# Sparse graph-attention kernel: step order and semaphore waits in the VectorE decode of packed adjacency codes

A Trainium2 kernel in raw Bass, reviewed for correctness before it was run.

## The reference

~~~python
import numpy as np
import jax
import jax.numpy as jnp
def _softmax(x, axis=-1):
    return jax.nn.softmax(x, axis=axis)
def _gelu(x):
    return jax.nn.gelu(x, approximate=True)
def _silu(x):
    return jax.nn.silu(x)
def _sigmoid(x):
    return jax.nn.sigmoid(x)
def _layernorm(x, axis=-1, eps=1e-05):
    m = jnp.mean(x, axis=axis, keepdims=True)
    v = jnp.var(x, axis=axis, keepdims=True)
    return (x - m) / jnp.sqrt(v + eps)
def _scatter_add(tgt, idx, src, axis=0):
    return tgt.at[idx].add(src)
def _segment_sum(src, seg, n):
    return jax.ops.segment_sum(src, seg, n)
kernel_name = 'mk_adj_preln_d1_adj_r2_a7cd4d'
def setup_inputs(seed: int=0):
    np.random.seed(seed)
    _w = jnp.asarray
    def _rec_inputs():
        import jax
        import jax.numpy as jnp
        _gk = jax.random.key(seed)
        x = -9.806e-05 + 1 * jax.random.normal(jax.random.fold_in(_gk, 1), (8192, 128), jnp.float32)
        _a = jax.random.bernoulli(jax.random.fold_in(_gk, 2), 0.000488281, (8192, 8192))
        _a = jnp.logical_or(_a, jnp.eye(8192, dtype=bool))
        _af = _a.astype(jnp.float32)
        adj = _af
        return (x, adj)
    x, adj = _rec_inputs()
    def _L0_gnn_setup():
        import jax, jax.numpy as jnp
        import numpy as np
        N, F_IN, HEADS, F_OUT = (2048, 128, 4, 32)
        DENSITY = 0.05
        key = jax.random.key(seed)
        k_x, k_adj, k_w, k_as, k_ad, k_b = jax.random.split(key, 6)
        x = jax.random.normal(k_x, (N, F_IN), dtype=jnp.float32)
        adj = (jax.random.uniform(k_adj, (N, N)) < DENSITY).astype(jnp.float32)
        adj = jnp.maximum(adj, jnp.eye(N, dtype=jnp.float32))
        weight = jax.random.normal(k_w, (HEADS * F_OUT, F_IN), dtype=jnp.float32) * 0.1
        att_src = jax.random.normal(k_as, (1, HEADS, F_OUT), dtype=jnp.float32) * 0.1
        att_dst = jax.random.normal(k_ad, (1, HEADS, F_OUT), dtype=jnp.float32) * 0.1
        bias = jax.random.normal(k_b, (HEADS * F_OUT,), dtype=jnp.float32) * 0.1
        return {'x': x, 'adj_matrix': adj, 'weight': weight, 'att_src': att_src, 'att_dst': att_dst, 'bias': bias}
    _L0_gnn_all = _L0_gnn_setup()
    _L0_gnn_in = {k: v for k, v in _L0_gnn_all.items() if k in ('weight', 'att_src', 'att_dst', 'bias')}
    del _L0_gnn_all
    return {'x': x, 'adj': adj, 'L0_gnn_weight': _L0_gnn_in['weight'], 'L0_gnn_att_src': _L0_gnn_in['att_src'], 'L0_gnn_att_dst': _L0_gnn_in['att_dst'], 'L0_gnn_bias': _L0_gnn_in['bias']}
def reference(x, adj, L0_gnn_weight, L0_gnn_att_src, L0_gnn_att_dst, L0_gnn_bias):
    import jax
    import jax.numpy as jnp
    def _L0_gnn_ref(x, adj_matrix, weight, att_src, att_dst, bias):
        import jax, jax.numpy as jnp
        import numpy as np
        N, F_IN, HEADS, F_OUT = (2048, 128, 4, 32)
        DENSITY = 0.05
        n = x.shape[0]
        heads = att_src.shape[1]
        f_out = weight.shape[0] // heads
        h_prime = (x @ weight.T).reshape(n, heads, f_out)
        alpha_src = jnp.sum(h_prime * att_src, axis=-1)
        alpha_dst = jnp.sum(h_prime * att_dst, axis=-1)
        C = alpha_src[None, :, :] + alpha_dst[:, None, :]
        adj_t = adj_matrix.T[..., None]
        tau = adj_t * jnp.exp(jnp.maximum(0.2 * C, C))
        tau_sum = jnp.sum(tau, axis=1, keepdims=True)
        att_weights = tau / tau_sum
        z = jnp.einsum('mnh,nhf->mhf', adj_t * att_weights, h_prime)
        return z.reshape(n, heads * f_out) + bias
    h = jnp.maximum(_layernorm(x, axis=-1), 0.0)
    x = x + _L0_gnn_ref(h, adj, L0_gnn_weight, L0_gnn_att_src, L0_gnn_att_dst, L0_gnn_bias)
    return x
_drawn_inputs = setup_inputs
def setup_inputs(seed=0):
    import zlib
    import numpy as np
    out = dict(_drawn_inputs(seed))
    spreads = {}
    factors = {}
    for name, (base, spread) in spreads.items():
        noise = np.random.default_rng([zlib.crc32(name.encode()), seed]).standard_normal(out[name].shape)
        drawn = base * np.exp(spread * noise) if base else spread * noise
        out[name] = jnp.asarray(drawn.astype(out[name].dtype))
    for name, factor in factors.items():
        out[name] = (out[name] * factor).astype(out[name].dtype)
    return out
~~~

## The kernel before

This version failed with a data race:

~~~text
RaceCondition: Single-core race (core 0)
READ(top_at) without proper synchronization with prior op WRITE(top_at) which is DVE instruction #319, but this READ is only synchronized with DVE instructions through #318.
Prior Instruction I-2394 : DVE MaxIndex wait:S[decode]>=8 out=[dt.uint32@top_at_set+24:[[32, 128], [1, 8]]] in=[dt.float32@top_code_set+24:[[32, 128], [1, 8]], dt.float32@codes_left_set:[[512, 128], [1, 512]]]  update:S[decode]++1
Current Instruction I-2396 : DVE TensorScalarPtr out=[dt.float32@src_base_set:[[32, 128], [1, 32]]] in=[dt.uint32@top_at_set:[[32, 128], [1, 32]], 16, -126] op0=AluOpType.mult reverse0=False op1=AluOpType.add reverse1=False apply_transpose=False is_tensor_scalar_addr=False is_scalar_tensor_tensor=False is_tensor_tensor_scan=False negate_second_output=False  update:S[decode]++1
~~~

~~~python
from contextlib import ExitStack
import concourse.bass as bass
from concourse import mybir
F32 = mybir.dt.float32
BF16 = mybir.dt.bfloat16
U32 = mybir.dt.uint32
I32 = mybir.dt.int32
ALU = mybir.AluOpType
ACT = mybir.ActivationFunctionType
AX_X = mybir.AxisListType.X
P = 128
HEADS = 4
EPS = 1e-5
SLOPE = 0.2
PACK = 16
GPT = P // PACK
TOP = 8
SLOTS = 2 * TOP
BITS = 3
BLOCKS = 6
EDGES = BLOCKS * P
PAIR = 2
BIAS_EXP = 127
MANTISSA = 23
class Steps:
    def __init__(self, sem, total, q):
        self.sem, self.total, self.base, self.n = sem, total, q * total, 0
    def mark(self, instruction):
        instruction.then_inc(self.sem, 1)
        self.n += 1
        return self.n
    def wait(self, engine, n=None):
        engine.wait_ge(self.sem, self.base + (self.n if n is None else n))
def const_layout(n_codes):
    widths = [("before", P), ("edge", EDGES), ("slot", SLOTS), ("edge_of", BLOCKS), ("pack", GPT)]
    at, cols = 0, {}
    for name, w in widths:
        cols[name] = (at, at + w)
        at += w
    return cols, at
def gat_kernel(nc, x, adj, weight, att_src, att_dst, bias, eye, consts, masks, out, force_dense=False):
    N, F = x.shape
    T = N // P
    PAIRS = T // PAIR
    FO = F // HEADS
    HC = FO + 1
    VAL = HEADS * HC
    ROW = VAL + HEADS
    EXT = F + 2 * HEADS
    CODES = N // PACK
    PG = 4
    GROUPS = T // PG
    RING = 8
    CHUNKS = RING // PAIR
    CT = T // CHUNKS
    NB = PAIR * BLOCKS
    C_OFF = SLOTS
    C_DST = C_OFF + 1
    C_HOT = C_DST + HEADS
    LW = C_HOT + P
    DC = 8
    DCHUNKS = T // DC
    assert CODES == 512 and LW * 3 <= 512
    cols, n_const = const_layout(CODES)
    table = nc.dram_tensor("node_table", (N, ROW), F32, kind="Internal").ap()
    with ExitStack() as ctx:
        def sb(name, shape, dt=F32):
            return ctx.enter_context(nc.sbuf_tensor(name, shape, dt))
        def psum(name, shape, dt=F32):
            return ctx.enter_context(nc.psum_tensor(name, shape, dt))
        def sem(name):
            return ctx.enter_context(nc.semaphore(name))
        ring = sb("ring", [P, RING, CT, PAIR * P])
        x_all = sb("x_all", [P, T, F])
        const_sb = sb("const_sb", [P, n_const])
        mask_sb = sb("mask_sb", [P, 2], U32)
        pack_w = sb("pack_w", [P, GPT], BF16)
        att_col = sb("att_col", [P, 2])
        alpha_dst = sb("alpha_dst", [P, T, HEADS])
        codes_left = sb("codes_left", [P, CODES])
        top_code = sb("top_code", [P, PAIR, SLOTS])
        top_at = sb("top_at", [P, PAIR, SLOTS], U32)
        src_base = sb("src_base", [P, PAIR, SLOTS])
        bit = sb("bit", [P, BITS, PAIR, SLOTS])
        rest = sb("rest", [P, BITS, PAIR, SLOTS])
        bit_at = sb("bit_at", [P, BITS, PAIR, SLOTS], U32)
        cand_raw = sb("cand_raw", [P, BITS, PAIR, SLOTS])
        cand = sb("cand", [P, PAIR, BITS, SLOTS])
        cand_left = sb("cand_left", [P, PAIR, BITS, SLOTS])
        is_src = sb("is_src", [P, PAIR, SLOTS])
        degree = sb("degree", [P, PAIR])
        lists = sb("lists", [P, 2, PAIR, LW])
        edge_end = sb("edge_end", [P, PAIR])
        over_slots = sb("over_slots", [P, PAIR])
        over_bits = sb("over_bits", [P, PAIR, SLOTS])
        over_edges = sb("over_edges", [P, PAIR])
        of_target = sb("of_target", [P, PAIR, EDGES])
        edge_rows = sb("edge_rows", [P, 2, NB, LW])
        place = sb("place", [P, NB])
        place_hot = sb("place_hot", [P, NB, SLOTS])
        src_next = sb("src_next", [P, NB])
        no_edge = sb("no_edge", [P, NB])
        is_edge = sb("is_edge", [P, 2, NB])
        src_idx = sb("src_idx", [P, 2, NB], U32)
        gathered = sb("gathered", [P, 2, NB, ROW])
        logit = sb("logit", [P, NB, HEADS])
        tau = sb("tau", [P, NB, HEADS])
        rden = sb("rden", [P, PAIR, HEADS])
        z_out = sb("z_out", [P, PAIR, F])
        over = sb("over", [P, 4])
        over_any = sb("over_any", [P, 1])
        flag = sb("flag", [P, 1], I32)
        stats = edge_rows[:, 0, 0:3, :].rearrange("p a b -> p (a b)")[:, 0:T * 6].rearrange("p (t s) -> p t s", s=6)
        moments = edge_rows[:, 0, 3, 0:2 * T].rearrange("p (t s) -> p t s", s=2)
        rstd = edge_rows[:, 0, 4, 0:T]
        var_eps = edge_rows[:, 0, 5, 0:T]
        rstd_sq = edge_rows[:, 0, 6, 0:T]
        x_norm = of_target[:, :, 0:PG * P].rearrange("p u (a f) -> p u a f", f=F)
        spare = edge_rows[:, 1].rearrange("p a b -> p (a b)")
        h_T = spare[:, 0:2 * PG * P].rearrange("p (u n) -> p u n", u=2)
        w_sb = spare[:, 1024:1024 + F]
        w_ext = spare[:, 1152:1152 + EXT]
        att_block = spare[:, 1288:1288 + 2 * HEADS]
        bias_sb = spare[:, 1296:1296 + F]
        ident = lists[:, 0, 0, C_HOT:LW]
        ones = of_target[:, 0, 0:P]
        table_rows = gathered[:, :, 0:PG, :]
        ring_flat = ring[:, :, :, :].rearrange("p a b c -> p (a b c)")
        at = [0]
        def carve(*shape):
            n = 1
            for s in shape:
                n *= s
            ap = ring_flat[:, at[0]:at[0] + n]
            at[0] += n
            names = "abcd"[:len(shape)]
            if len(shape) == 1:
                return ap
            return ap.rearrange(f"p ({' '.join(names)}) -> p {' '.join(names)}", **dict(zip(names, shape)))
        d_adj = carve(2, DC, P)
        d_src = carve(2, DC, ROW)
        d_diag = carve(HEADS, P)
        d_dst = carve(HEADS, P)
        d_tau = carve(DC, HEADS, P)
        d_tau_flat = d_tau.rearrange("p a b c -> p (a b c)")
        d_acc = carve(VAL)
        d_rden = carve(HEADS)
        d_z = carve(F)
        ps_codes = psum("ps_codes", [P, 2, PAIR, CODES])
        ps_edge = psum("ps_edge", [P, 2, 512])
        ps_sum = psum("ps_sum", [P, 512])
        ps_misc = psum("ps_misc", [P, 512])
        def edge_view(ap):
            return ap[:, :, 0:3 * LW].rearrange("p k (b c) -> p k b c", c=LW)
        names = """consts_in att_zeroed att_ready pack_ready ones_ready projection_ready projection_kept
            moments_ready root_ready root_done rstd_ready normed turned relued projected rows_kept rows_in0 rows_in1
            gather_zeroed over_zeroed
            ring_free packed codes_free top_found decode degree_ready offset_done lists_done
            first_found of_target_ready edges_spread edges_kept
            place_steps idx_ready idx_used gathered0 gathered1 logit_added logit_ready tau_ready tau_masked weighted summed
            rden_ready z_scaled z_ready z_stored
            over_ready over_summed flag_ready
            d_adj0 d_adj1 d_src0 d_src1 d_diag_ready d_dst_done d_dst_kept d_logit d_exp d_tau_ready d_product d_added
            d_rden_ready d_z_scaled d_z_ready d_z_stored""".split()
        S = {n: sem(n) for n in names}
        ring_in = [sem(f"ring_in{k}") for k in range(RING)]
        ring_used = [sem(f"ring_used{k}") for k in range(RING)]
        N_CONST_DMAS = 12
        block = ctx.enter_context(nc.Block())
        before = const_sb[:, cols["before"][0]:cols["before"][1]]
        edge_no = const_sb[:, cols["edge"][0]:cols["edge"][1]]
        slot_no = const_sb[:, cols["slot"][0]:cols["slot"][1]]
        edge_of = const_sb[:, cols["edge_of"][0]:cols["edge_of"][1]]
        pack_f = const_sb[:, cols["pack"][0]:cols["pack"][1]]
        def lagged(i, u, lag):
            n = u - lag
            return i + n // 2, n % 2
        def slots(engine, slot, first, last, even_from, even_to):
            for s in range(first, even_from):
                slot(s // 2, s % 2, s)
            with engine.Fori(even_from // 2, even_to // 2) as i:
                for u in range(2):
                    slot(i, u, None)
            for s in range(even_to, last):
                slot(s // 2, s % 2, s)
        @block.sync
        def _(sp):
            for u in range(2):
                for b in range(PAIR):
                    sp.dma_start(lists[:, u, b, C_HOT:LW], eye).then_inc(S["consts_in"], 16)
            sp.dma_start(const_sb[:, :], consts).then_inc(S["consts_in"], 16)
            sp.dma_start(mask_sb[:, :], masks).then_inc(S["consts_in"], 16)
            sp.dma_start(w_sb, weight).then_inc(S["consts_in"], 16)
            sp.dma_start(att_col[:, 0:1], att_src.rearrange("a h f -> (h f) a")).then_inc(S["consts_in"], 16)
            sp.dma_start(att_col[:, 1:2], att_dst.rearrange("a h f -> (h f) a")).then_inc(S["consts_in"], 16)
            sp.dma_start(bias_sb, bias.rearrange("(a f) -> a f", a=1).to_broadcast([P, F])
                         ).then_inc(S["consts_in"], 16)
            for half in range(2):
                rows = slice(half * T // 2, (half + 1) * T // 2)
                sp.dma_start(x_all[:, rows, :], x.rearrange("(t p) f -> p t f", p=P)[:, rows, :]
                             ).then_inc(S["consts_in"], 16)
            with sp.Fori(0, PAIRS // 2) as i:
                for k in range(RING):
                    u, c = k // CHUNKS, k % CHUNKS
                    sp.wait_ge(ring_used[k], i + 1)
                    sp.dma_start(ring[:, k], adj[c * CT * P:(c + 1) * CT * P, bass.ds((2 * i + u) * PAIR * P, PAIR * P)]
                                 .rearrange("(t p) m -> p t m", p=P)).then_inc(ring_in[k], 16)
            sp.wait_ge(S["z_stored"], 16 * PAIRS)
            sp.wait_ge(S["flag_ready"], 1)
            with sp.If(sp.value_load(flag[0:1, 0:1], min_val=0, max_val=P * 4) > 0):
                with sp.Fori(0, T) as m:
                    for c in range(DCHUNKS):
                        sp.wait_ge(S["d_product"], m * DCHUNKS + (c if c > 1 else 1))
                        sp.dma_start(d_adj[:, c % 2], adj[c * DC * P:(c + 1) * DC * P, bass.ds(m * P, P)]
                                     .rearrange("(t p) m -> p t m", p=P)).then_inc(S[f"d_adj{c % 2}"], 16)
                        sp.dma_start(d_src[:, c % 2], table[c * DC * P:(c + 1) * DC * P, :]
                                     .rearrange("(t p) c -> p t c", p=P)).then_inc(S[f"d_src{c % 2}"], 16)
                    sp.wait_ge(S["d_z_ready"], m + 1)
                    sp.dma_start(out[bass.ds(m * P, P), :], d_z).then_inc(S["d_z_stored"], 16)
                sp.wait_ge(S["d_z_stored"], 16 * T)
        @block.gpsimd
        def _(pool):
            for k in range(RING):
                pool.sem_inc(ring_used[k], 1)
            pool.wait_ge(S["normed"], GROUPS)
            nc.gpsimd.tensor_tensor(x_all[:, :, :], x_all[:, :, :],
                                    bias_sb.unsqueeze(1).to_broadcast([P, T, F]), ALU.add
                                    ).then_inc(S["gather_zeroed"], 1)
            pool.wait_ge(S["rows_in0"], 16 * GROUPS // 2)
            pool.wait_ge(S["rows_in1"], 16 * GROUPS // 2)
            nc.gpsimd.memset(gathered[:, :, :, :], 0.0).then_inc(S["gather_zeroed"], 1)
            pool.wait_ge(S["gather_zeroed"], 2)
            with pool.Fori(0, PAIRS // 2) as i:
                for u in range(2):
                    q = 2 * i + u
                    pool.wait_ge(S["idx_ready"], q + 1)
                    pool.wait_ge(S["summed"], q + 1)
                    for b in range(NB):
                        pool.indirect_dma_start(gathered[:, u, b, :], None, table[:, :],
                                                bass.IndirectOffsetOnAxis(src_idx[:, u, b:b + 1], 0),
                                                bounds_check=N - 1, oob_is_err=False
                                                ).then_inc(S[f"gathered{u}"], 16)
        @block.tensor
        def _(pe):
            pe.sem_inc(S["summed"], 2)
            pe.sem_inc(S["d_product"], 1)
            pe.wait_ge(S["consts_in"], 16 * N_CONST_DMAS)
            pe.wait_ge(S["att_ready"], 1)
            pe.transpose(ps_misc[:, 0:F], w_sb, ident)
            pe.matmul(ps_misc[:, F:EXT], w_sb, att_block, start=True, stop=True
                      ).then_inc(S["projection_ready"], 1)
            turned_at = [ps_sum, ps_misc]
            def turn(g, u):
                pe.wait_ge(S["normed"], g + 1)
                pe.wait_ge(S["relued"], g + 1)
                for a in range(PG):
                    last = pe.transpose(turned_at[u][:, a * P:(a + 1) * P], x_norm[:, u, a, :], ident)
                last.then_inc(S["turned"], 1)
            def project(g, u):
                pe.wait_ge(S["relued"], g + 3)
                pe.wait_ge(S["rows_kept"], g + 1)
                for a in range(PG):
                    last = pe.matmul(ps_edge[:, a // 2, (a % 2) * EXT:(a % 2 + 1) * EXT], h_T[:, u, a * P:(a + 1) * P],
                                     w_ext, start=True, stop=True)
                last.then_inc(S["projected"], 1)
            pe.wait_ge(S["projection_kept"], 1)
            turn(0, 0)
            with pe.Fori(0, GROUPS // 2 - 1) as i:
                turn(2 * i + 1, 1)
                project(2 * i, 0)
                turn(2 * i + 2, 0)
                project(2 * i + 1, 1)
            turn(GROUPS - 1, 1)
            project(GROUPS - 2, 0)
            project(GROUPS - 1, 1)
            pe.wait_ge(S["rows_kept"], GROUPS + 1)
            def pack(i, u, c):
                q = 2 * i + u
                if c == 0:
                    pe.wait_ge(S["codes_free"], q + 1)
                k = u * CHUNKS + c
                pe.wait_ge(ring_in[k], 16 * i + 16)
                halves = ring[:, k].rearrange("p t m -> p (t m)").bitcast(BF16).rearrange(
                    "p (t b m e) -> p t b m e", b=PAIR, m=P, e=2)
                for b in range(PAIR):
                    for t in range(CT):
                        at_code = (c * CT + t) * GPT
                        last = pe.matmul(ps_codes[:, u, b, at_code:at_code + GPT], halves[:, t, b, :, 1],
                                         pack_w[:, :], start=True, stop=True)
                last.then_inc(ring_used[k], 1)
            def offsets(i, u):
                q = 2 * i + u
                pe.wait_ge(S["degree_ready"], q + 1)
                pe.wait_ge(S["lists_done"], q + 1)
                pe.matmul(ps_misc[:, 0:PAIR], before, degree[:, :], start=True, stop=True
                          ).then_inc(S["offset_done"], 1)
            def spread(i, u):
                q = 2 * i + u
                for b in range(PAIR):
                    pe.wait_ge(S["of_target_ready"], 2 * q + (b + 1))
                    pe.wait_ge(S["edges_kept"], 2 * q + (b + 1))
                    for e in range(BLOCKS):
                        last = pe.matmul(ps_edge[:, e // 3, (e % 3) * LW:(e % 3 + 1) * LW],
                                         of_target[:, b, e * P:(e + 1) * P], lists[:, u, b, :], start=True, stop=True)
                    last.then_inc(S["edges_spread"], 1)
            def sum_edges(i, u):
                q = 2 * i + u
                pe.wait_ge(S["weighted"], q + 1)
                pe.wait_ge(S["z_scaled"], q + 1)
                for b in range(PAIR):
                    for e in range(BLOCKS):
                        n = b * BLOCKS + e
                        last = pe.matmul(ps_sum[:, b * VAL:(b + 1) * VAL], edge_rows[:, u, n, C_HOT:LW],
                                         gathered[:, u, n, 0:VAL], start=(e == 0), stop=(e == BLOCKS - 1))
                last.then_inc(S["summed"], 1)
            for c in range(CHUNKS):
                pack(0, 0, c)
            def slot(i, u, s):
                nxt, three = lagged(i, u, -1), lagged(i, u, 2)
                more, body, back = (s is None or s + 1 < PAIRS), (s is None or s < PAIRS), (s is None or s >= 2)
                for c in range(CHUNKS):
                    if more:
                        pack(*nxt, c)
                    if c == 1 and body:
                        offsets(i, u)
                    if c == 2 and back:
                        sum_edges(*three)
                if body:
                    spread(i, u)
            slots(pe, slot, 0, PAIRS + 2, 2, PAIRS - 2)
            pe.wait_ge(S["over_ready"], 1)
            pe.wait_ge(S["ones_ready"], 1)
            pe.matmul(ps_misc[:, 0:4], ones, over[:, :], start=True, stop=True).then_inc(S["over_summed"], 1)
            pe.wait_ge(S["flag_ready"], 1)
            with pe.If(pe.value_load(flag[0:1, 0:1], min_val=0, max_val=P * 4) > 0):
                with pe.Fori(0, T) as m:
                    pe.wait_ge(S["d_diag_ready"], m + 1)
                    pe.matmul(ps_misc[:, :], ones, d_diag.rearrange("p h m -> p (h m)"), start=True, stop=True
                              ).then_inc(S["d_dst_done"], 1)
                    for c in range(DCHUNKS):
                        k = m * DCHUNKS + c
                        pe.wait_ge(S["d_tau_ready"], k + 1)
                        pe.wait_ge(S["d_added"], k + 1)
                        for h in range(HEADS):
                            for t in range(DC):
                                last = pe.matmul(ps_sum[:, h * HC:(h + 1) * HC], d_tau[:, t, h, :],
                                                 d_src[:, c % 2, t, h * HC:(h + 1) * HC],
                                                 start=(t == 0), stop=(t == DC - 1))
                        last.then_inc(S["d_product"], 1)
        @block.scalar
        def _(act):
            act.sem_inc(S["relued"], 2)
            act.sem_inc(S["edges_kept"], 1)
            act.wait_ge(S["projection_ready"], 1)
            nc.scalar.copy(w_ext, ps_misc[:, 0:EXT]).then_inc(S["projection_kept"], 1)
            act.wait_ge(S["root_ready"], 1)
            nc.scalar.activation(rstd, var_eps, ACT.Sqrt).then_inc(S["root_done"], 1)
            turned_at = [ps_sum, ps_misc]
            with act.Fori(0, GROUPS // 2) as i:
                for u in range(2):
                    g = 2 * i + u
                    act.wait_ge(S["turned"], g + 1)
                    act.wait_ge(S["projected"], g + 1)
                    nc.scalar.activation(h_T[:, u, :], turned_at[u][:, :], ACT.Relu).then_inc(S["relued"], 1)
                    act.wait_ge(S["rows_kept"], g + 2)
                    act.dma_start(table[bass.ds(g * PG * P, PG * P), :].rearrange("(a p) c -> p a c", p=P),
                                  table_rows[:, u]).then_inc(S[f"rows_in{u}"], 16)
            act.wait_ge(S["gather_zeroed"], 2)
            def keep_edges(i, u):
                q = 2 * i + u
                act.wait_ge(S["summed"], q + 1)
                for b in range(PAIR):
                    act.wait_ge(S["edges_spread"], 2 * q + (b + 1))
                    nc.scalar.copy(edge_rows[:, u, b * BLOCKS:(b + 1) * BLOCKS, :].rearrange("p (k b) c -> p k b c", k=2),
                                   edge_view(ps_edge)).then_inc(S["edges_kept"], 1)
            def exponentials(i, u):
                q = 2 * i + u
                act.wait_ge(S["logit_ready"], q + 1)
                nc.scalar.activation(tau[:, :, :], logit[:, :, :], ACT.Exp).then_inc(S["tau_ready"], 1)
            def store(i, u):
                q = 2 * i + u
                act.wait_ge(S["z_ready"], q + 1)
                act.dma_start(out[bass.ds(q * PAIR * P, PAIR * P), :].rearrange("(b p) f -> p b f", p=P)
                              if not isinstance(q, int) else
                              out[q * PAIR * P:(q + 1) * PAIR * P, :].rearrange("(b p) f -> p b f", p=P),
                              z_out[:, :, :]).then_inc(S["z_stored"], 16)
            def slot(i, u, s):
                if s is None or 2 <= s < PAIRS + 2:
                    exponentials(*lagged(i, u, 2))
                if s is None or s < PAIRS:
                    keep_edges(i, u)
                if s is None or s >= 3:
                    store(*lagged(i, u, 3))
            slots(act, slot, 0, PAIRS + 3, 4, PAIRS)
            act.wait_ge(S["flag_ready"], 1)
            with act.If(act.value_load(flag[0:1, 0:1], min_val=0, max_val=P * 4) > 0):
                with act.Fori(0, T) as m:
                    for c in range(DCHUNKS):
                        act.wait_ge(S["d_logit"], 2 * (m * DCHUNKS + c) + 2)
                        nc.scalar.activation(d_tau_flat, d_tau_flat, ACT.Exp).then_inc(S["d_exp"], 1)
        @block.vector
        def _(dve):
            dve.sem_inc(S["rows_kept"], 1)
            dve.sem_inc(S["projected"], 2)
            dve.sem_inc(S["codes_free"], 2)
            dve.sem_inc(S["lists_done"], 1)
            dve.sem_inc(S["z_scaled"], 1)
            dve.sem_inc(S["d_added"], 1)
            v = nc.vector
            v.memset(att_block, 0.0).then_inc(S["att_zeroed"], 1)
            dve.wait_ge(S["att_zeroed"], 1)
            dve.wait_ge(S["consts_in"], 16 * N_CONST_DMAS)
            for h in range(HEADS):
                for k in range(2):
                    last = v.tensor_copy(att_block[FO * h:FO * (h + 1), k * HEADS + h:k * HEADS + h + 1],
                                         att_col[FO * h:FO * (h + 1), k:k + 1])
            last.then_inc(S["att_ready"], 1)
            v.tensor_copy(pack_w[:, :], pack_f)
            v.memset(over[:, :], 0.0)
            v.memset(over_slots[:, :], 0.0)
            v.memset(over_bits[:, :, :], 0.0)
            v.memset(over_edges[:, :], 0.0).then_inc(S["over_zeroed"], 1)
            for t in range(T):
                last = v.bn_stats(stats[:, t, :], x_all[:, t, :])
            last.then_inc(S["moments_ready"], 1)
            dve.wait_ge(S["moments_ready"], 1)
            for t in range(T):
                last = v.bn_aggr(moments[:, t, :], stats[:, t, :])
            last.then_inc(S["moments_ready"], 1)
            dve.wait_ge(S["moments_ready"], 2)
            v.tensor_scalar(var_eps, moments[:, :, 1], EPS, None, ALU.add).then_inc(S["root_ready"], 1)
            dve.wait_ge(S["root_done"], 1)
            r = Steps(S["rstd_ready"], 5, 0)
            r.mark(v.reciprocal(rstd, rstd))
            r.wait(dve)
            r.mark(v.tensor_tensor(rstd_sq, rstd, rstd, ALU.mult))
            r.wait(dve)
            r.mark(v.tensor_tensor(rstd_sq, rstd_sq, var_eps, ALU.mult))
            r.wait(dve)
            r.mark(v.tensor_scalar(rstd_sq, rstd_sq, -0.5, 1.5, ALU.mult, ALU.add))
            r.wait(dve)
            r.mark(v.tensor_tensor(rstd, rstd, rstd_sq, ALU.mult))
            r.wait(dve)
            v.memset(table_rows, 1.0)
            def normalise(g, u):
                for a in range(PG):
                    t = g * PG + a
                    one = (lambda ap: ap[:, bass.ds(t, 1)]) if not isinstance(t, int) else (lambda ap: ap[:, t:t + 1])
                    last = v.tensor_scalar(x_norm[:, u, a, :], one(x_all[:, :, :]).rearrange("p a f -> p (a f)"),
                                           one(moments[:, :, 0]), one(rstd), ALU.subtract, ALU.mult)
                last.then_inc(S["normed"], 1)
            def keep_rows(g, u):
                for k in range(2):
                    got = ps_edge[:, k, 0:2 * EXT].rearrange("p (a c) -> p a c", c=EXT)
                    rows = table_rows[:, u, 2 * k:2 * k + 2, :]
                    v.tensor_copy(rows[:, :, 0:VAL].rearrange("p a (h c) -> p a h c", c=HC)[:, :, :, 0:FO],
                                  got[:, :, 0:F].rearrange("p a (h c) -> p a h c", c=FO))
                    v.tensor_copy(rows[:, :, VAL:ROW], got[:, :, F:F + HEADS])
                    at_tile = g * PG + 2 * k
                    dst = alpha_dst[:, bass.ds(at_tile, 2), :] if not isinstance(g, int) else alpha_dst[:, at_tile:at_tile + 2, :]
                    last = v.tensor_copy(dst, got[:, :, F + HEADS:EXT])
                last.then_inc(S["rows_kept"], 1)
            for g in range(2):
                normalise(g, g)
            for g in range(GROUPS):
                u = g % 2
                dve.wait_ge(S["projected"], g + 3)
                if g >= 2:
                    dve.wait_ge(S[f"rows_in{u}"], 16 * (g // 2))
                keep_rows(g, u)
                if g + 2 < GROUPS:
                    normalise(g + 2, u)
            dve.wait_ge(S["over_zeroed"], 1)
            E_STEPS = 25
            def extract(i, u):
                q = 2 * i + u
                st = Steps(S["decode"], E_STEPS, q)
                for k in range(CHUNKS):
                    dve.wait_ge(ring_used[u * CHUNKS + k], i + 2)
                dve.wait_ge(S["edges_spread"], 2 * q - 2) if not isinstance(q, int) or q >= 2 else None
                for b in range(PAIR):
                    codes = ps_codes[:, u, b, :]
                    first, second = top_code[:, b, 0:TOP], top_code[:, b, TOP:SLOTS]
                    a = st.mark(v.max(first, codes))
                    st.wait(dve, a)
                    st.mark(v.max_index(top_at[:, b, 0:TOP], first, codes))
                    ins = v.match_replace(codes_left[:, :], first, codes, 0.0)
                    if b == PAIR - 1:
                        ins.then_inc(S["codes_free"], 1)
                        dve.wait_ge(S["codes_free"], q + 3)
                    else:
                        a = st.mark(ins)
                        st.wait(dve, a)
                    a = st.mark(v.max(second, codes_left[:, :]))
                    st.wait(dve, a)
                    st.mark(v.max_index(top_at[:, b, TOP:SLOTS], second, codes_left[:, :]))
                mask = mask_sb[:, 0:1].unsqueeze(2).to_broadcast([P, PAIR, SLOTS])
                shift = mask_sb[:, 1:2].unsqueeze(2).unsqueeze(3).to_broadcast([P, BITS, PAIR, SLOTS])
                left = top_code[:, :, :]
                for k in range(BITS):
                    st.mark(v.tensor_tensor(bit[:, k].bitcast(U32), left.bitcast(U32), mask, ALU.bitwise_and))
                    if k == 0:
                        st.mark(v.tensor_scalar(src_base[:, :, :], top_at[:, :, :], float(PACK), float(1 - BIAS_EXP),
                                                ALU.mult, ALU.add))
                        st.wait(dve, st.n - 1)
                    else:
                        st.wait(dve)
                    st.mark(v.tensor_tensor(rest[:, k], left, bit[:, k], ALU.subtract))
                    if k < BITS - 1:
                        st.wait(dve)
                    left = rest[:, k]
                st.mark(v.tensor_tensor(bit_at[:, :, :, :].rearrange("p k b s -> p (k b s)"),
                                        bit[:, :, :, :].rearrange("p k b s -> p (k b s)").bitcast(U32),
                                        mask_sb[:, 1:2].to_broadcast([P, BITS * PAIR * SLOTS]), ALU.logical_shift_right))
                st.wait(dve)
                st.mark(v.tensor_tensor(cand_raw[:, :, :, :].rearrange("p k b s -> p k (b s)"),
                                        bit_at[:, :, :, :].rearrange("p k b s -> p k (b s)"),
                                        src_base[:, :, :].rearrange("p b s -> p (b s)").unsqueeze(1)
                                        .to_broadcast([P, BITS, PAIR * SLOTS]), ALU.add))
                st.wait(dve)
                for b in range(PAIR):
                    st.mark(v.scalar_tensor_tensor(cand[:, b], bit[:, :, b, :], 0.0, cand_raw[:, :, b, :],
                                                   ALU.is_gt, ALU.mult))
                st.wait(dve)
                for b in range(PAIR):
                    flat = cand[:, b].rearrange("p k s -> p (k s)")
                    flat_left = cand_left[:, b].rearrange("p k s -> p (k s)")
                    st.mark(v.max(lists[:, u, b, 0:TOP], flat))
                    st.wait(dve)
                    ins = v.match_replace(flat_left, lists[:, u, b, 0:TOP], flat, 0.0)
                    st.mark(ins) if b == 0 else ins.then_inc(S["top_found"], 1)
                    st.wait(dve) if b == 0 else dve.wait_ge(S["top_found"], q + 1)
                    last = st.mark(v.max(lists[:, u, b, TOP:SLOTS], flat_left))
                st.wait(dve, last)
                assert st.n == E_STEPS, st.n
                v.tensor_scalar(is_src[:, :, :], lists[:, u, :, 0:SLOTS], 0.0, None, ALU.is_gt).then_inc(S["first_found"], 1)
                dve.wait_ge(S["first_found"], 3 * q + 1)
                v.tensor_reduce(degree[:, :], is_src[:, :, :], AX_X, ALU.add).then_inc(S["degree_ready"], 1)
                v.tensor_tensor(over_slots[:, :], over_slots[:, :], top_code[:, :, SLOTS - 1], ALU.max)
                v.tensor_tensor(over_bits[:, :, :], over_bits[:, :, :], rest[:, BITS - 1], ALU.max)
            def list_edges(i, u):
                q = 2 * i + u
                dve.wait_ge(S["offset_done"], q + 1)
                v.tensor_copy(lists[:, u, :, C_OFF], ps_misc[:, 0:PAIR])
                v.tensor_tensor(edge_end[:, :], ps_misc[:, 0:PAIR], degree[:, :], ALU.add).then_inc(S["lists_done"], 1)
                at_tile = q * PAIR
                d = alpha_dst[:, bass.ds(at_tile, PAIR), :] if not isinstance(q, int) else alpha_dst[:, at_tile:at_tile + PAIR, :]
                v.tensor_copy(lists[:, u, :, C_DST:C_DST + HEADS], d)
                v.tensor_tensor(over_slots[:, :], over_slots[:, :], lists[:, u, :, SLOTS - 1], ALU.max)
                dve.wait_ge(S["lists_done"], q + 2)
                if not isinstance(q, int) or q >= 1:
                    dve.wait_ge(S["edges_spread"], 2 * q)
                v.tensor_tensor(over_edges[:, :], over_edges[:, :], edge_end[:, :], ALU.max)
                for b in range(PAIR):
                    v.tensor_scalar(of_target[:, b, :], edge_no, lists[:, u, b, C_OFF:C_OFF + 1], None, ALU.is_ge
                                    ).then_inc(S["first_found"], 1)
                    dve.wait_ge(S["first_found"], 3 * q + (b + 2))
                    v.scalar_tensor_tensor(of_target[:, b, :], edge_no, edge_end[:, b:b + 1], of_target[:, b, :],
                                           ALU.is_lt, ALU.mult).then_inc(S["of_target_ready"], 1)
                    dve.wait_ge(S["of_target_ready"], 2 * q + (b + 1))
            def pick_sources(i, u):
                q = 2 * i + u
                st = Steps(S["place_steps"], 5, q)
                dve.wait_ge(S["edges_kept"], 2 * q + 3)
                if not isinstance(q, int) or q >= 2:
                    dve.wait_ge(S[f"gathered{u}"], i * (16 * NB))
                got = edge_rows[:, u]
                st.mark(v.tensor_tensor(place[:, :].rearrange("p (b e) -> p b e", b=PAIR),
                                        edge_of.unsqueeze(1).to_broadcast([P, PAIR, BLOCKS]),
                                        got[:, :, C_OFF].rearrange("p (b e) -> p b e", b=PAIR), ALU.subtract))
                st.wait(dve)
                st.mark(v.tensor_tensor(place_hot[:, :, :], slot_no.unsqueeze(1).to_broadcast([P, NB, SLOTS]),
                                        place[:, :].unsqueeze(2).to_broadcast([P, NB, SLOTS]), ALU.is_equal))
                st.wait(dve)
                st.mark(v.tensor_tensor(place_hot[:, :, :], place_hot[:, :, :], got[:, :, 0:SLOTS], ALU.mult))
                st.wait(dve)
                st.mark(v.tensor_reduce(src_next[:, :], place_hot[:, :, :], AX_X, ALU.add))
                st.wait(dve)
                st.mark(v.tensor_scalar(no_edge[:, :], src_next[:, :], 0.5, float(2 * N), ALU.is_lt, ALU.mult))
                v.tensor_scalar(is_edge[:, u, :], src_next[:, :], 0.5, None, ALU.is_gt)
                st.wait(dve)
                v.scalar_tensor_tensor(src_idx[:, u, :], src_next[:, :], -1.0, no_edge[:, :], ALU.add, ALU.add
                                       ).then_inc(S["idx_ready"], 1)
            def logits(i, u):
                q = 2 * i + u
                dve.wait_ge(S[f"gathered{u}"], i * (16 * NB) + 16 * NB)
                v.tensor_tensor(logit[:, :, :], gathered[:, u, :, VAL:ROW], edge_rows[:, u, :, C_DST:C_DST + HEADS],
                                ALU.add).then_inc(S["logit_added"], 1)
                dve.wait_ge(S["logit_added"], q + 1)
                v.scalar_tensor_tensor(logit[:, :, :], logit[:, :, :], SLOPE, logit[:, :, :], ALU.mult, ALU.max
                                       ).then_inc(S["logit_ready"], 1)
            def weigh(i, u):
                q = 2 * i + u
                dve.wait_ge(S["tau_ready"], q + 1)
                v.tensor_tensor(tau[:, :, :], tau[:, :, :], is_edge[:, u, :].unsqueeze(2).to_broadcast([P, NB, HEADS]),
                                ALU.mult).then_inc(S["tau_masked"], 1)
                dve.wait_ge(S["tau_masked"], q + 1)
                rows = gathered[:, u, :, 0:VAL].rearrange("p e (h c) -> p e h c", c=HC)
                v.tensor_tensor(rows, rows, tau[:, :, :].unsqueeze(3).to_broadcast([P, NB, HEADS, HC]), ALU.mult
                                ).then_inc(S["weighted"], 1)
            def finish(i, u):
                q = 2 * i + u
                dve.wait_ge(S["summed"], q + 3)
                sums = ps_sum[:, 0:PAIR * VAL].rearrange("p (b h c) -> p b h c", b=PAIR, c=HC)
                v.reciprocal(rden[:, :, :], sums[:, :, :, FO]).then_inc(S["rden_ready"], 1)
                if not isinstance(q, int) or q >= 1:
                    dve.wait_ge(S["z_stored"], q * 16)
                dve.wait_ge(S["rden_ready"], q + 1)
                v.tensor_tensor(z_out[:, :, :].rearrange("p b (h c) -> p b h c", c=FO), sums[:, :, :, 0:FO],
                                rden[:, :, :].unsqueeze(3).to_broadcast([P, PAIR, HEADS, FO]), ALU.mult
                                ).then_inc(S["z_scaled"], 1)
                dve.wait_ge(S["z_scaled"], q + 2)
                at_tile = q * PAIR
                xs = x_all[:, bass.ds(at_tile, PAIR), :] if not isinstance(q, int) else x_all[:, at_tile:at_tile + PAIR, :]
                v.tensor_tensor(z_out[:, :, :], z_out[:, :, :], xs, ALU.add).then_inc(S["z_ready"], 1)
            def slot(i, u, s):
                if s is None or s < PAIRS:
                    extract(i, u)
                if s is None or 1 <= s < PAIRS + 1:
                    pick_sources(*lagged(i, u, 1))
                if s is None or 2 <= s < PAIRS + 2:
                    logits(*lagged(i, u, 2))
                if s is None or s < PAIRS:
                    list_edges(i, u)
                if s is None or 2 <= s < PAIRS + 2:
                    weigh(*lagged(i, u, 2))
                if s is None or s >= 3:
                    finish(*lagged(i, u, 3))
            dve.wait_ge(S["gather_zeroed"], 2)
            slots(dve, slot, 0, PAIRS + 3, 4, PAIRS)
            v.tensor_reduce(over[:, 0:1], over_slots[:, :], AX_X, ALU.max)
            v.tensor_reduce(over[:, 1:2], over_bits[:, :, :].rearrange("p b s -> p (b s)"), AX_X, ALU.max)
            v.tensor_reduce(over[:, 2:3], over_edges[:, :], AX_X, ALU.max).then_inc(S["over_zeroed"], 1)
            v.memset(ones, 1.0).then_inc(S["ones_ready"], 1)
            dve.wait_ge(S["over_zeroed"], 2)
            v.tensor_scalar(over[:, 0:2], over[:, 0:2], 0.0, None, ALU.is_gt)
            v.tensor_scalar(over[:, 2:3], over[:, 2:3], float(EDGES if not force_dense else 0), None, ALU.is_gt
                            ).then_inc(S["over_ready"], 1)
            dve.wait_ge(S["over_summed"], 1)
            v.tensor_reduce(over_any[:, :], ps_misc[:, 0:4], AX_X, ALU.add).then_inc(S["over_zeroed"], 1)
            dve.wait_ge(S["over_zeroed"], 3)
            v.tensor_copy(flag[:, :], over_any[:, :]).then_inc(S["flag_ready"], 1)
            dve.wait_ge(S["flag_ready"], 1)
            with dve.If(dve.value_load(flag[0:1, 0:1], min_val=0, max_val=P * 4) > 0):
                with dve.Fori(0, T) as m:
                    v.tensor_tensor(d_diag, ident.unsqueeze(1).to_broadcast([P, HEADS, P]),
                                    alpha_dst[:, bass.ds(m, 1), :].rearrange("p a h -> p (a h)").unsqueeze(2)
                                    .to_broadcast([P, HEADS, P]), ALU.mult).then_inc(S["d_diag_ready"], 1)
                    v.memset(d_acc, 0.0)
                    dve.wait_ge(S["d_dst_done"], m + 1)
                    v.tensor_copy(d_dst.rearrange("p h m -> p (h m)"), ps_misc[:, :]).then_inc(S["d_dst_kept"], 1)
                    dve.wait_ge(S["d_dst_kept"], m + 1)
                    for c in range(DCHUNKS):
                        k = m * DCHUNKS + c
                        dve.wait_ge(S[f"d_adj{c % 2}"], m * (8 * DCHUNKS) + 16 * (c // 2 + 1))
                        dve.wait_ge(S[f"d_src{c % 2}"], m * (8 * DCHUNKS) + 16 * (c // 2 + 1))
                        v.tensor_tensor(d_tau, d_dst.unsqueeze(1).to_broadcast([P, DC, HEADS, P]),
                                        d_src[:, c % 2, :, VAL:ROW].unsqueeze(3).to_broadcast([P, DC, HEADS, P]), ALU.add
                                        ).then_inc(S["d_logit"], 1)
                        dve.wait_ge(S["d_logit"], 2 * k + 1)
                        v.scalar_tensor_tensor(d_tau_flat, d_tau_flat, SLOPE, d_tau_flat, ALU.mult, ALU.max
                                               ).then_inc(S["d_logit"], 1)
                        dve.wait_ge(S["d_exp"], k + 1)
                        v.tensor_tensor(d_tau, d_tau, d_adj[:, c % 2].unsqueeze(2).to_broadcast([P, DC, HEADS, P]), ALU.mult
                                        ).then_inc(S["d_tau_ready"], 1)
                        dve.wait_ge(S["d_product"], k + 2)
                        v.tensor_tensor(d_acc, d_acc, ps_sum[:, 0:VAL], ALU.add).then_inc(S["d_added"], 1)
                        dve.wait_ge(S["d_added"], k + 2)
                    acc = d_acc.rearrange("p (h c) -> p h c", c=HC)
                    v.reciprocal(d_rden, acc[:, :, FO]).then_inc(S["d_rden_ready"], 1)
                    dve.wait_ge(S["d_rden_ready"], m + 1)
                    dve.wait_ge(S["d_z_stored"], m * 16)
                    v.tensor_tensor(d_z.rearrange("p (h c) -> p h c", c=FO), acc[:, :, 0:FO],
                                    d_rden.unsqueeze(2).to_broadcast([P, HEADS, FO]), ALU.mult).then_inc(S["d_z_scaled"], 1)
                    dve.wait_ge(S["d_z_scaled"], m + 1)
                    v.tensor_tensor(d_z, d_z, x_all[:, bass.ds(m, 1), :].rearrange("p a f -> p (a f)"), ALU.add
                                    ).then_inc(S["d_z_ready"], 1)
                    dve.wait_ge(S["d_z_ready"], m + 1)
def kernel(x, adj, L0_gnn_weight, L0_gnn_att_src, L0_gnn_att_dst, L0_gnn_bias):
    import numpy as np
    import concourse.bacc as bacc
    from concourse.bass_utils import run_bass_kernel_spmd
    cols, n_const = const_layout(x.shape[0] // PACK)
    p = np.arange(P)
    consts = np.zeros((P, n_const), np.float32)
    eye = np.eye(P, dtype=np.float32)
    consts[:, slice(*cols["before"])] = p[:, None] < p[None, :]
    consts[:, slice(*cols["edge"])] = np.arange(EDGES)
    consts[:, slice(*cols["slot"])] = np.arange(SLOTS)
    consts[:, slice(*cols["edge_of"])] = np.arange(BLOCKS)[None, :] * P + p[:, None]
    consts[:, slice(*cols["pack"])] = (p[:, None] // PACK == np.arange(GPT)) * 2.0 ** (p[:, None] % PACK)
    masks = np.zeros((P, 2), np.uint32)
    masks[:, 0], masks[:, 1] = 0xFF800000, MANTISSA
    nc = bacc.Bacc("TRN2", target_bir_lowering=False, num_devices=1)
    host = {"x": x, "adj": adj, "weight": L0_gnn_weight, "att_src": L0_gnn_att_src, "att_dst": L0_gnn_att_dst,
            "bias": L0_gnn_bias, "eye": eye, "consts": consts, "masks": masks}
    arrays, args = {}, []
    for name, a in host.items():
        a = np.ascontiguousarray(a)
        arrays[f"in_{name}"] = a
        args.append(nc.dram_tensor(f"in_{name}", a.shape, mybir.dt.from_np(a.dtype), kind="ExternalInput").ap())
    out = nc.dram_tensor("out", x.shape, mybir.dt.float32, kind="ExternalOutput").ap()
    gat_kernel(nc, *args, out)
    return run_bass_kernel_spmd(nc, [arrays], core_ids=[0]).results[0]["out"]
~~~

## The change

The kernel packs each target's adjacency column into 16-bit codes on TensorE, takes the largest codes, and peels up to three set bits from each on VectorE to list source nodes. It then gathers those rows, forms attention weights and sums them per target, with a dense fallback behind an overflow flag. The change computes `src_base` from `top_at` in the second bit step rather than the first. By then the last `max_index` has been waited for, and the operation still fills the gap between a mask and the subtraction that needs it.

~~~diff
--- before.py
+++ after.py
@@ -498,9 +498,9 @@
                 shift = mask_sb[:, 1:2].unsqueeze(2).unsqueeze(3).to_broadcast([P, BITS, PAIR, SLOTS])
                 left = top_code[:, :, :]
                 for k in range(BITS):
                     st.mark(v.tensor_tensor(bit[:, k].bitcast(U32), left.bitcast(U32), mask, ALU.bitwise_and))
-                    if k == 0:
+                    if k == 1:
                         st.mark(v.tensor_scalar(src_base[:, :, :], top_at[:, :, :], float(PACK), float(1 - BIAS_EXP),
                                                 ALU.mult, ALU.add))
                         st.wait(dve, st.n - 1)
                     else:
~~~

## The check

The check is the build for the chip, then a run in the instruction-level simulator with its race detector on. The run must end, and the outputs must be finite and agree with the reference within bounds. The ways it can end:

A. it passes
B. a data race: two accesses to the same memory (SBUF, PSUM or DRAM) that nothing orders, a PSUM bank conflict among them
C. a semaphore race: a wait that different increments can meet, or an increment or clear that is not ordered with a wait and can change what the wait sees
D. deadlock or hang: instructions wait on each other for ever, whether the build finds the cycle, the simulator stops, or the run times out
E. NaN or inf turns up in an output or on the way
F. wrong values: finite, but they differ from the reference by more than the check allows
G. a read of memory that was never written or still holds another tile's data, or an access out of bounds
H. the build refuses the kernel: no space, an operand or instruction that the hardware rules do not allow, or a check of the builder such as low-precision accumulation
I. the chip stops the program with an error

## The review, before the run

**The changed steps, counted.** The two passes over `b` mark 9 steps, and the last `max_index` is step 9. With k=0, the mask is 10, the wait is for 10, `rest[0]` is 11, and the wait is for 11. With k=1, the mask is 12, `src_base` is 13, `st.wait(dve, st.n - 1)` waits for 12, `rest[1]` is 14, and the wait is for 14. With k=2, the mask is 15 with a wait, and `rest[2]` is 16. The shift is 17, `cand_raw` 18, the two `cand` steps 19 and 20, and the list steps 21 to 25. `E_STEPS = 25` still holds.

`src_base` now reads `top_at` after waits for 10 and 11, so step 9 is covered. `cand_raw` reads `src_base` after waits for 14 and 17. The reported race is closed.

**The rest of the loop.** The earlier run stopped in the first `extract`, so it says nothing about the code after that point.

- `ps_codes`: `codes_free` starts at 2, and PE waits `q + 1`, so `extract(q-2)` has finished reading. Safe.
- `lists[u]`: `extract` waits `edges_spread >= 2q-2`, so `spread(q-2)` is done. Safe.
- `of_target`: waits `edges_spread >= 2q`. `first_found` counts 3q+1, 3q+2, 3q+3. Safe.
- `ps_edge` and `edge_rows`: `edges_kept` starts at 1 against `2 * q + (b + 1)`. ACT waits `summed >= q+1` before overwriting. Safe.
- `gathered` and `src_idx`: 12 DMAs of 16 make 192 per trip. The waits are for full totals, and the next gathers need a later `idx_ready`. Safe.
- `tau`, `logit`, `ps_sum`, `z_out`: ordered by `logit_ready`, `tau_masked`, `z_scaled` and `z_stored`. Safe.
- Order of engines: PE runs `offsets(q)` before `sum_edges(q-2)` before `spread(q)`. DVE runs `list_edges(q)` before `weigh(q-2)`. No cycle found.
- Numerics: codes are at most 65535 and exact in fp32. Unused edges get index 16383, are skipped by the bounds check and are masked by `is_edge`. Allocation is unchanged.

**The place of least trust: `over_slots` in slot 0.** `extract` ends with `v.tensor_reduce(degree...)`, which increments `degree_ready`. After it comes `v.tensor_tensor(over_slots[:, :], over_slots[:, :], top_code[:, :, SLOTS - 1], ALU.max)`, which increments nothing, and then the `over_bits` update, which also increments nothing.

`list_edges` later reads `over_slots` again in `v.tensor_tensor(over_slots[:, :], over_slots[:, :], lists[:, u, :, SLOTS - 1], ALU.max)`. Its own `dve.wait_ge(S["lists_done"], q + 2)` comes after that read.

From slot 1 on, `pick_sources` stands between the two and waits on `place_steps`, which covers the first update. In slot 0, `if s is None or 1 <= s < PAIRS + 1` leaves `pick_sources` out, and `logits` is left out too.

The only wait left between them is `dve.wait_ge(S["offset_done"], q + 1)`. PE raised that after `degree_ready`, so it orders DVE only through the reduction. If the reduction is DVE instruction k, the write of `over_slots` is k+1 and the read is k+6, known to be synchronized only through k. No other PE wait before `offset_done` carries a later DVE instruction.

Queue order does not close this. The Trainium skill's VectorE page says the pipeline drain is not a data-visibility fence for a same-engine read after a write. That page does report that one intervening operation hid the effect on silicon. The detector, however, flagged `top_at` with the mask operation in between, so it appears to count semaphores and not distance. Four instructions between would then not help.

The remaining doubt is whether the detector forgives a longer distance. If it does, nothing else found stands in the way of a pass.

Chances: A 0.27, B 0.64, C 0.01, D 0.02, E 0.01, F 0.03, G 0.01, H 0.01, I 0.00.

Forecast: B

## The result

The version failed with a data race.

~~~text
RaceCondition: Single-core race (core 0)
READ(over_slots) without proper synchronization with prior op WRITE(over_slots) which is DVE instruction #339, but this READ is only synchronized with DVE instructions through #338.
Prior Instruction I-2428 : DVE TensorTensor out=[dt.float32@over_slots_set:[[2, 128], [1, 2]]] in=[dt.float32@over_slots_set:[[2, 128], [1, 2]], dt.float32@top_code_set+15:[[32, 128], [16, 2]]] op=AluOpType.max 
Current Instruction I-2434 : DVE TensorTensor out=[dt.float32@over_slots_set:[[2, 128], [1, 2]]] in=[dt.float32@over_slots_set:[[2, 128], [1, 2]], dt.float32@lists_set+15:[[596, 128], [149, 2]]] op=AluOpType.max 
~~~

## The repair

A later version passed the same check. Against the failing version:

~~~diff
--- before.py
+++ after.py
@@ -92,6 +92,7 @@
         lists = sb("lists", [P, 2, PAIR, LW])
         edge_end = sb("edge_end", [P, PAIR])
         over_slots = sb("over_slots", [P, PAIR])
+        over_lists = sb("over_lists", [P, PAIR])
         over_bits = sb("over_bits", [P, PAIR, SLOTS])
         over_edges = sb("over_edges", [P, PAIR])
         of_target = sb("of_target", [P, PAIR, EDGES])
@@ -418,6 +419,7 @@
             v.tensor_copy(pack_w[:, :], pack_f)
             v.memset(over[:, :], 0.0)
             v.memset(over_slots[:, :], 0.0)
+            v.memset(over_lists[:, :], 0.0)
             v.memset(over_bits[:, :, :], 0.0)
             v.memset(over_edges[:, :], 0.0).then_inc(S["over_zeroed"], 1)
             for t in range(T):
@@ -546,7 +548,7 @@
                 at_tile = q * PAIR
                 d = alpha_dst[:, bass.ds(at_tile, PAIR), :] if not isinstance(q, int) else alpha_dst[:, at_tile:at_tile + PAIR, :]
                 v.tensor_copy(lists[:, u, :, C_DST:C_DST + HEADS], d)
-                v.tensor_tensor(over_slots[:, :], over_slots[:, :], lists[:, u, :, SLOTS - 1], ALU.max)
+                v.tensor_tensor(over_lists[:, :], over_lists[:, :], lists[:, u, :, SLOTS - 1], ALU.max)
                 dve.wait_ge(S["lists_done"], q + 2)
                 if not isinstance(q, int) or q >= 1:
                     dve.wait_ge(S["edges_spread"], 2 * q)
@@ -630,11 +632,12 @@
             slots(dve, slot, 0, PAIRS + 3, 4, PAIRS)
             v.tensor_reduce(over[:, 0:1], over_slots[:, :], AX_X, ALU.max)
             v.tensor_reduce(over[:, 1:2], over_bits[:, :, :].rearrange("p b s -> p (b s)"), AX_X, ALU.max)
-            v.tensor_reduce(over[:, 2:3], over_edges[:, :], AX_X, ALU.max).then_inc(S["over_zeroed"], 1)
+            v.tensor_reduce(over[:, 2:3], over_lists[:, :], AX_X, ALU.max)
+            v.tensor_reduce(over[:, 3:4], over_edges[:, :], AX_X, ALU.max).then_inc(S["over_zeroed"], 1)
             v.memset(ones, 1.0).then_inc(S["ones_ready"], 1)
             dve.wait_ge(S["over_zeroed"], 2)
-            v.tensor_scalar(over[:, 0:2], over[:, 0:2], 0.0, None, ALU.is_gt)
-            v.tensor_scalar(over[:, 2:3], over[:, 2:3], float(EDGES if not force_dense else 0), None, ALU.is_gt
+            v.tensor_scalar(over[:, 0:3], over[:, 0:3], 0.0, None, ALU.is_gt)
+            v.tensor_scalar(over[:, 3:4], over[:, 3:4], float(EDGES if not force_dense else 0), None, ALU.is_gt
                             ).then_inc(S["over_ready"], 1)
             dve.wait_ge(S["over_summed"], 1)
             v.tensor_reduce(over_any[:, :], ps_misc[:, 0:4], AX_X, ALU.add).then_inc(S["over_zeroed"], 1)
~~~

## Which parts matter

Each of these was run through the same check:

- only the part of the repair at lines 95 to 95 (from `over_bits = sb("over_bits", [P, PAIR, SLOTS])`) of the failing version: failed with a data race, as before
- the repair without its part at lines 421 to 421 (from `v.memset(over_bits[:, :, :], 0.0)`) of the failing version: read memory that it had not written, or went out of bounds ("RuntimeError: Attempt to read data for sbuf tensor over_lists (id: 28) accessed memory that's uninitialized")
- the repair without its part at lines 549 to 549 (from `v.tensor_tensor(over_slots[:, :], over_slots[:, :], lists[:, u, :, SLO`) of the failing version: failed with a data race, as before
- the repair without its part at lines 633 to 637 (from `v.tensor_reduce(over[:, 2:3], over_edges[:, :], AX_X, ALU.max).then_in`) of the failing version: passed the check

## Why

**The fault.** Two updates of one accumulator are not ordered in slot 0. `extract` ends with three VectorE instructions. The reduction into `degree` increments `degree_ready`. After it comes `v.tensor_tensor(over_slots[:, :], over_slots[:, :], top_code[:, :, SLOTS - 1], ALU.max)`, then the `over_bits` update. Neither of these two increments anything. `list_edges` reads and rewrites `over_slots` with `v.tensor_tensor(over_slots[:, :], over_slots[:, :], lists[:, u, :, SLOTS - 1], ALU.max)`. Its `dve.wait_ge(S["lists_done"], q + 2)` stands one line below that read, too late to cover it.

**Which trip.** The earlier message gives `max_index` as DVE instruction #319 with `wait:S[decode]>=8`. Each trip adds 25 to `decode`, so 8 belongs to trip 0. The change only moves one instruction among those that follow, so the count can go on:

- #320 to #326: three masks, three `rest` steps and `src_base`.
- #327 shift, #328 `cand_raw`, #329 and #330 `cand`.
- #331 to #336: the six list steps.
- #337 `is_src`, #338 the `degree` reduction, #339 the `over_slots` write.

These are the numbers in the message: the write is #339, and the read is synchronized only through #338.

**Why only through #338.** In slot 0, `if s is None or 1 <= s < PAIRS + 1` skips `pick_sources`, and `logits` is skipped too. The only wait left before the read is `dve.wait_ge(S["offset_done"], q + 1)`. PE raises that after waiting for `degree_ready`, which #338 incremented. PE also waits for `lists_done`, but in trip 0 the initial `dve.sem_inc(S["lists_done"], 1)` meets that wait. Nothing carries #339. From slot 1 on, `pick_sources` waits for its own later instructions through `place_steps`, and so covers the earlier update.

**What the repair does.** It gives the second maximum its own buffer, `over_lists`, and the line in `list_edges` now uses that buffer. Each accumulator is then read again only one trip later or in the final reductions. By then `list_edges` has waited on `first_found` and `of_target_ready`, which come from later VectorE instructions than either update. The unordered pair no longer exists, so this cures the fault and does not merely silence the check.

**Which lines matter, by the runs.**

- The declaration alone failed with the same kind of race. A buffer that nothing uses changes nothing.
- The repair without the changed line in `list_edges` also failed with the race. That line removes the fault.
- The repair without `v.memset(over_lists[:, :], 0.0)` read uninitialised memory. The memset is needed because the new accumulator reads itself on its first update.
- The repair without the final reductions and comparisons passed. They have nothing to do with the race.

Those final lines still matter to the function. Without them `over_lists` never reaches `flag`. A target with more than 16 sources packed into fewer than 16 codes, none with more than three bits, would then lose sources without taking the dense fallback, unless another test raised the flag. No run shows such an input. Column 3 of `over` was already zeroed and already summed, so the edge test could move there.

**The change itself.** Moving `src_base` to `k == 1` put it behind waits for steps 10 and 11, which cover step 9. The `top_at` message did not come back. The change did not cause the `over_slots` fault: both of its lines stand unchanged in the earlier version, whose run stopped before them.

**Not settled.** An increment on the first `over_slots` update with a wait before the second would probably serve as well; not run.

## On a chip

Harm on a chip is unlikely: four VectorE instructions and a wait on PE lie between the write and the read, and the Trainium skill's VectorE page reports that one intervening operation removed the stale reads in the cases it measured. Those cases were other operations, so this is an inference; a stale read here would lose trip 0's code-overflow value, though 16 nonzero codes also give at least 16 candidates, so the list value should still set `flag`. The detector objects because no semaphore orders the pair.

## The review in hindsight

The review named the fault, its slot and the right letter. The deciding step was to follow the loop's edge case: in slot 0 the guard `1 <= s < PAIRS + 1` drops `pick_sources`, whose `place_steps` waits cover the update in every later slot. It then asked which VectorE instruction the one remaining wait, on `offset_done`, really vouches for. It placed the write one past the last synchronized instruction, and the message shows that as #339 against #338.

It also declined to take the queue's order as an answer, because the earlier `top_at` report had already flagged a pair with one instruction between. The doubt it kept, that the detector might forgive a longer distance, was fair before the run. The run closes it: four instructions between did not help. No real flaw shows.

## What to carry to other kernels

In a software-pipelined loop, check the first and last trips apart from the steady state: a stage that is skipped there may hold the only wait that ordered two other stages. When an engine waits on a partner, find which of its own instructions raised the semaphore the partner waited for. Anything issued after that one, even the very next instruction, is not covered by that wait. A running maximum updated in place from two stages can be such a pair, and giving each stage its own initialised accumulator removed the race here.
